# A change to a kernel

A Trainium2 kernel in raw Bass. Each change is traced through the code before it is run; then its result is given, and at the end why.

## The inputs

From the reference program:

~~~python
kernel_name = 'mk_prb_d1_jaxref_r8_c0a80e'
~~~

The reference program's inputs, by name, type and shape:

~~~text
L0_attn_x: float32 [8, 512, 128]
L0_attn_Wq: float32 [128, 128]
L0_attn_Wk: float32 [128, 128]
L0_attn_Wv: float32 [128, 128]
L0_attn_Wg: float32 [128, 128]
L0_attn_Wgt: float32 [128, 16]
L0_attn_Wo: float32 [128, 128]
L0_ffn_attn_norm_w: float32 [128]
L0_ffn_ffn_norm_w: float32 [128]
L0_ffn_qkv_w: float32 [128, 1536]
L0_ffn_qkv_b: float32 [1536]
L0_ffn_proj_w: float32 [1024, 128]
L0_ffn_proj_b: float32 [128]
L0_ffn_attn_sink: float32 [16]
L0_ffn_gate_w: float32 [128, 32]
L0_ffn_gate_b: float32 [32]
L0_ffn_W_up: float32 [32, 128, 256]
L0_ffn_W_down: float32 [32, 128, 128]
~~~

## The kernel

This version passes the check below. Parts that the changes do not touch are left out, as marked.

~~~python
from contextlib import ExitStack, contextmanager
import numpy as np
import concourse.bass as bass
from concourse import mybir
F32 = mybir.dt.float32
F32R = mybir.dt.float32r
BF16 = mybir.dt.bfloat16
I32 = mybir.dt.int32
U32 = mybir.dt.uint32
ALU = mybir.AluOpType
ACT = mybir.ActivationFunctionType
AXX = mybir.AxisListType.X
P = 128
B, T, D = 8, 512, 128
TB = T // P
NT = B * TB
LN_EPS = 1e-5
RMS_EPS_R = 1e-6
RMS_EPS_F = 1e-5
HR, DR = 16, 8
H, KV, DH = 16, 4, 64
HG = H // KV
NQ = H // 2
NCH = NQ + KV // 2
E, TOPK, DFF = 32, 4, 128
NBLK = (B * T * TOPK + E * (P - 1)) // P + 1
BPI = 40
NBLK = -(-NBLK // BPI) * BPI
SLOTS = NBLK * P
NEG = -1e30
NEG_R = -30000.0
def bc(ap, shape):
    return ap.to_broadcast(shape)
# ... lines 34 to 40 left out
    def wait(self, n=None):
        self.eng.wait_ge(self.sem, self.n if n is None else n)
@contextmanager
def semaphores(nc, names):
    with ExitStack() as ctx:
        s = {n: ctx.enter_context(nc.semaphore(n)) for n in names.split()}
        yield s
        for q in s.values():
            nc.gpsimd.sem_clear(q)
        nc.all_engine_barrier()
# ... lines 51 to 82 left out
            def _(act):
                n = 0
                for src, dst in ((a["qkv_b"][H * DH + KV * DH:], m.vb[:]), (a["proj_b"], m.projb[:]),
                                 (a["gate_b"], m.gateb[:]), (a["attn_sink"], m.sink[:])):
                    act.dma_start(dst, src.rearrange("(o n) -> o n", o=1).partition_broadcast(P)).then_inc(s["prepared"], 16)
                    n += 1
                act.wait_ge(s["prepared"], 16 * n)
            @block.gpsimd
            def _(pool):
                nc.gpsimd.memset(m.zero[:], 0.0).then_inc(s["zeroed"], 1)
# ... lines 93 to 95 left out
                own = Steps(dve, s2["own"])
# ... lines 97 to 117 left out
            def _(pe):
                pe.matmul(m.ps[:, 0, 0:NCH], m.swap_rows[:], m.qkb[:], start=True, stop=True).then_inc(s2["ident_bf"], 1)
            @block.scalar
            def _(act):
                act.wait_ge(s2["ident_bf"], 1)
                act.copy(m.qkb_swap[:], m.ps[:, 0, 0:NCH]).then_inc(s2["ident_bf"], 1)
                act.wait_ge(s2["ident_bf"], 2)
# ... lines 125 to 139 left out
                    own = Steps(dve, s["own"])
# ... lines 141 to 152 left out
                    nc.vector.tensor_scalar(m.ve[:, 12:12 + TB], m.ve[:, 8:8 + TB], RMS_EPS_F, None, ALU.add).then_inc(s["ms_ready"], 1)
# ... lines 154 to 168 left out
                def _(pool):
                    pool.wait_ge(s["ve_ready"], 1)
                    nc.gpsimd.tensor_tensor(m.r1[:, 0:TB], m.ve[:, 0:TB], m.minus_half[:, 0:TB], ALU.pow).then_inc(s["r1_ready"], 1)
                    pool.wait_ge(s["ms_ready"], 1)
                    nc.gpsimd.tensor_tensor(m.r2[:, 0:TB], m.ve[:, 12:12 + TB], m.minus_half[:, 0:TB], ALU.pow).then_inc(s["r2_ready"], 1)
                @block.tensor
                def _(pe):
                    for t in range(TB):
                        pe.wait_ge(s["xn_ready"], t + 1)
                        mm = pe.transpose(m.ps[:, 0, t * P:(t + 1) * P], m.xs[:, t, :], m.ident[:])
                    mm.then_inc(s["xn_T"], 1)
                    for t in range(TB):
                        pe.wait_ge(s["h_ready"], t + 1)
                        mm = pe.transpose(m.ps[:, 1, t * P:(t + 1) * P], m.hs[:, t, :], m.ident[:])
                    mm.then_inc(s["h_T"], 1)
                    pe.wait_ge(s["xT_ready"], 1)
                    for t in range(TB):
                        mm = pe.matmul(m.ps[:, 2, t * HR:(t + 1) * HR], m.xTs[:, t * P:(t + 1) * P], m.wgt[:], start=True, stop=True)
                    mm.then_inc(s["z_done"], 1)
                @block.scalar
                def _(act):
                    act.wait_ge(s["xn_T"], 1)
                    act.copy(m.xTs[:], m.ps[:, 0, :]).then_inc(s["xT_ready"], 1)
                    act.wait_ge(s["xT_ready"], 1)
                    act.copy(m.xT[:, bass.ds(b * T, T)], m.xTs[:]).then_inc(s["ev"], 1)
def gates(nc, m):
    with semaphores(nc, "dve e_ready l_ready g_ready bc_done rem_done tot_done exps parts_ready T_done T_free") as s:
        with nc.Block() as block:
            NC = NT * HR
# ... lines 198 to 207 left out
                nc.vector.tensor_scalar(m.gt[:], a1, 1.0 / 16.0, None, ALU.mult).then_inc(s["g_ready"], 1)
# ... lines 209 to 244 left out
            def _(act):
                a1, a2, a3 = big[:, 0:NC], big[:, NC:2 * NC], big[:, 2 * NC:3 * NC]
                act.wait_ge(s["dve"], 1)
                act.activation(a2, a1, ACT.Exp).then_inc(s["e_ready"], 1)
                act.wait_ge(s["e_ready"], 1)
                act.activation(a3, a2, ACT.Ln, bias=1.0).then_inc(s["l_ready"], 1)
                act.wait_ge(s["bc_done"], 1)
                act.wait_ge(s["parts_ready"], 1)
                act.activation(m.e_in[:], m.ps[:, 0, :], ACT.Exp).then_inc(s["exps"], 1)
                act.wait_ge(s["rem_done"], 1)
                act.activation(m.e_out[:], m.ps[:, 1, :], ACT.Exp).then_inc(s["exps"], 1)
                act.wait_ge(s["dve"], 7)
                act.activation(m.decay_tile_e[:], m.decay_tile[:], ACT.Exp).then_inc(s["exps"], 1)
TABLES = ["ident", "rope_cos", "rope_sin", "window", "future", "upto", "after", "before",
# ... lines 259 to 282 left out
def attention(nc, m):
    U = TB * KV
# ... lines 285 to 287 left out
    with nc.Fori(0, B) as b:
        with semaphores(nc, names) as s:
            S = [m.ps[:, 2 * i:2 * i + 2, :].rearrange("p k n -> p (k n)").rearrange("p (j w) -> p j w", j=HG) for i in range(2)]
# ... lines 291 to 401 left out
                            nc.vector.tensor_tensor(m.v[:, t + i, :], m.ps[:, 4 + t // 2, 256 * i:256 * i + 256], m.vb[:], ALU.add).then_inc(s["v_ready"], 1)
# ... lines 403 to 519 left out
                        nc.gpsimd.tensor_scalar(m.ms3[:, q:q + 1], m.ssq[:, q:q + 1], 1.0 / D, RMS_EPS_F, ALU.mult, ALU.add).then_inc(s["ms_ready"], 1)
# ... lines 521 to 526 left out
def routing(nc, m):
    TE = NT * E
    with semaphores(nc, "top own before_done count_done mask_ready exp_ready neg_ready pool") as s:
        onehot = [m.big[:, k * TE:(k + 1) * TE] for k in range(TOPK)]
        def t3(ap):
            return ap.rearrange("p (t e) -> p t e", e=E)
        with nc.Block() as block:
            @block.vector
            def _(dve):
                own = Steps(dve, s["own"])
# ... lines 537 to 601 left out
            def _(pe):
                pe.wait_ge(s["mask_ready"], 1)
                for i in range(2):
                    pe.matmul(m.ps[:, i, :], m.before_bf[:], m.chosen_bf[:, 512 * i:512 * i + 512], start=True, stop=True).then_inc(s["before_done"], 1)
                for i in range(2):
                    pe.matmul(m.ps[:, 2 + i, :], m.ones_bf[:], m.chosen_bf[:, 512 * i:512 * i + 512], start=True, stop=True).then_inc(s["count_done"], 1)
            @block.scalar
            def _(act):
                act.wait_ge(s["own"], 2 * NT + 8)
                nc.scalar.activation(m.gexp[:], m.gatew4[:], ACT.Exp).then_inc(s["exp_ready"], 1)
                act.wait_ge(s["exp_ready"], 1)
def retention(nc, m, a, half):
    names = ("in_ready q_proj k_proj v_proj g_proj squared eg_done ms_ready r_ready own own_gate qn_ready kn_ready v_ready g_ready q4_hi k4_hi "
             "q4_ready k4_ready qd_ready kd_ready TQ_done TK_done TD_done TQ_ev TK_ev TD_ev arg_done A_done D_ready At_ready "
             "o_done kv_done kvm_ready S_ready rhs_pool osq_done ms16_ready r16_ready on_ready og_ready TG_done TG_ev wo_done "
             "out_done copied rhs_ready added stored")
    U = TB * 4
    NCP = 3
    QB, KB, VB, GB = range(4)
    TQ, TK, OB, TD = range(4)
    ARG, SC = (4, 5), (6, 7)
    with ExitStack() as ctx:
        moved = m.moved
        turn_no = ctx.enter_context(nc.Fori(0, B // 2))
        b = turn_no + half * (B // 2)
        with semaphores(nc, names) as s, nc.Block() as block:
            def t3(ap, n=P):
                return ap.rearrange("p (t n) -> p t n", n=n)
            def heads(ap):
                return ap.rearrange("p (h d) -> p h d", d=DR)
            @block.tensor
            def _(pe):
                pe.wait_ge(s["in_ready"], 1)
                for bank, done in ((QB, "q_proj"), (KB, "k_proj"), (VB, "v_proj"), (GB, "g_proj")):
                    for t in range(TB):
                        mm = pe.matmul(m.ps[:, bank, t * P:(t + 1) * P], m.xTs[:, t * P:(t + 1) * P], m.wr[:, bank * P:(bank + 1) * P],
                                       start=True, stop=True)
                    mm.then_inc(s[done], 1)
                def turn(t):
                    if t == 0:
                        pe.wait_ge(s["q4_ready"], 1)
                        pe.wait_ge(s["qn_ready"], 1)
                    else:
                        pe.wait_ge(s["TQ_ev"], t)
                    for c in range(4):
                        mm = pe.transpose(m.ps[:, TQ, c * P:(c + 1) * P], m.q4[:, t, c * P:(c + 1) * P].bitcast(F32), m.ident[:])
                    mm.then_inc(s["TQ_done"], 1)
                    if t == 0:
                        pe.wait_ge(s["k4_ready"], 1)
                        pe.wait_ge(s["kn_ready"], 1)
                    else:
                        pe.wait_ge(s["TK_ev"], t)
                    for c in range(4):
                        mm = pe.transpose(m.ps[:, TK, c * P:(c + 1) * P], m.k4[:, t, c * P:(c + 1) * P].bitcast(F32), m.ident[:])
                    mm.then_inc(s["TK_done"], 1)
                def exponents(u):
                    t, hg = divmod(u, 4)
                    if u >= 2:
                        pe.wait_ge(s["D_ready"], u - 1)
                    if u % 8 == 0:
                        pe.wait_ge(s[("rhs_ready", "rhs_pool")[t // 2]], 1)
                    row = 64 * (t % 2)
                    pe.matmul(m.ps[:, ARG[u % 2], :], m.ident_bf[:], m.future_bf[:].rearrange("p j i -> p (j i)"), start=True, stop=False)
                    pe.matmul(m.ps[:, ARG[u % 2], :], m.argLs[row:row + 64, t // 2, :], m.argRx[row:row + 64, t // 2, hg:HR:4, :],
                              start=False, stop=True).then_inc(s["arg_done"], 1)
                def scores(u):
                    t, hg = divmod(u, 4)
                    if hg == 0:
                        pe.wait_ge(s["TQ_ev"], t + 1)
                        pe.wait_ge(s["TK_ev"], t + 1)
                    if u >= 2:
                        pe.wait_ge(s["At_ready"], u - 1)
# ... lines 674 to 677 left out
                def out_cross(t):
                    if t == 0:
                        pe.wait_ge(s["v_ready"], 1)
                    pe.wait_ge(s["S_ready"], t + 1)
                    pe.matmul(m.ps[:, OB, t * P:(t + 1) * P], m.qdT[:, t * P:(t + 1) * P], m.state[:], start=True, stop=False, skip_group_check=True)
                def out_intra(u):
                    t, hg = divmod(u, 4)
                    pe.wait_ge(s["At_ready"], u + 1)
                    for c in range(4):
                        h = 4 * c + hg
                        mm = pe.matmul(m.ps[:, OB, t * P + h * DR:t * P + (h + 1) * DR], m.At[:, u % NCP, c, :], m.vn[:, t * P + h * DR:t * P + (h + 1) * DR],
                                       start=False, stop=(h == HR - 1), skip_group_check=True)
                    mm.then_inc(s["o_done"], 1)
                def update(t):
                    if t >= 1:
                        pe.wait_ge(s["kvm_ready"], t)
                    pe.matmul(m.ps[:, TD, 0:P], m.kd[:, t * P:(t + 1) * P], m.vn[:, t * P:(t + 1) * P], start=True, stop=True).then_inc(s["kv_done"], 1)
                exponents(0)
                exponents(1)
                turn(0)
                pe.wait_ge(s["qd_ready"], 1)
                pe.wait_ge(s["g_ready"], 1)
                for t in range(TB):
                    mm = pe.transpose(m.ps[:, TD, t * P:(t + 1) * P], m.qd[:, t * P:(t + 1) * P], m.ident[:])
                mm.then_inc(s["TD_done"], 1)
                scores(0)
                scores(1)
                pe.wait_ge(s["kd_ready"], 1)
                pe.wait_ge(s["TD_ev"], 1)
                for u in range(U):
# ... lines 708 to 711 left out
                    if hg == 0:
                        out_cross(t)
                        if t + 1 < TB:
                            update(t)
                    if hg == 1 and t + 1 < TB:
                        turn(t + 1)
                    out_intra(u)
                pe.wait_ge(s["og_ready"], 1)
                for t in range(TB):
                    mm = pe.transpose(m.ps[:, TQ, t * P:(t + 1) * P], m.eg[:, t * P:(t + 1) * P], m.ident[:])
                mm.then_inc(s["TG_done"], 1)
                pe.wait_ge(s["TG_ev"], 1)
                for t in range(TB):
                    mm = pe.matmul(m.ps[:, TK, t * P:(t + 1) * P], m.qdT[:, t * P:(t + 1) * P], m.wo[:], start=True, stop=True)
                mm.then_inc(s["wo_done"], 1)
            @block.vector
            def _(dve):
                own = Steps(dve, s["own"])
                own(nc.vector.tensor_copy(m.argLs[:], m.argL[:, bass.ds(2 * b, 2), :].bitcast(F32)))
                nc.vector.tensor_tensor(m.argRx[:, 0, :, :], bc(m.argR[:, bass.ds(2 * b, 1), :].bitcast(F32), [P, HR, P]),
                                        bc(m.arg_head[:, :, None], [P, HR, P]), ALU.mult).then_inc(s["rhs_ready"], 1)
                own(nc.vector.tensor_copy(m.e_in_s[:], m.e_in[:, bass.ds(b * TB * HR, TB * HR)]))
                own(nc.vector.tensor_copy(m.e_out_s[:], m.e_out[:, bass.ds(b * TB * HR, TB * HR)]))
                own(nc.vector.tensor_copy(m.decay_s[:], m.decay_tile_e[:, bass.ds(b * TB, TB)]))
                nc.vector.memset(m.state[:], 0.0).then_inc(s["S_ready"], 1)
                own.wait()
                dve.wait_ge(s["squared"], 2 * TB)
                own(nc.vector.tensor_scalar(m.ms3[:, TB:3 * TB], m.ssq[:, TB:3 * TB], 1.0 / D, RMS_EPS_R, ALU.mult, ALU.add))
                dve.wait_ge(s["squared"], 3 * TB)
                nc.vector.tensor_scalar(m.ms3[:, 0:TB], m.ssq[:, 0:TB], float(DR) / D, DR * RMS_EPS_R, ALU.mult, ALU.add).then_inc(s["ms_ready"], 1)
                dve.wait_ge(s["eg_done"], 1)
                nc.vector.tensor_scalar(m.eg[:], m.eg[:], 1.0, None, ALU.add).then_inc(s["own_gate"], 1)
                dve.wait_ge(s["own_gate"], 1)
                nc.vector.reciprocal(m.sg[:], m.eg[:]).then_inc(s["own_gate"], 1)
                dve.wait_ge(s["own_gate"], 2)
                nc.vector.tensor_tensor(m.sg[:], m.ps[:, GB, :], m.sg[:], ALU.mult).then_inc(s["g_ready"], 1)
                dve.wait_ge(s["r_ready"], 1)
                for n, (bank, dst, done) in enumerate(((QB, m.qn, "qn_ready"), (KB, m.kn, "kn_ready"), (VB, m.vn, "v_ready"))):
                    nc.vector.tensor_tensor(t3(dst[:]), t3(m.ps[:, bank, :]), bc(m.rr[:, n * TB:(n + 1) * TB, None], [P, TB, P]), ALU.mult).then_inc(s[done], 1)
                q4 = m.q4[:].rearrange("p t (h r d) -> p (t h) r d", r=4, d=DR)
                k4 = m.k4[:].rearrange("p t (h r d) -> p (t h) r d", r=4, d=DR)
                qn, kn = heads(m.qn[:])[:, :, None, :], heads(m.kn[:])[:, :, None, :]
                both = [P, TB * HR, 2, DR]
                dve.wait_ge(s["q4_hi"], 1)
                nc.vector.tensor_tensor(q4[:, :, 1:4:2, :], bc(qn, both), q4[:, :, 0:4:2, :].bitcast(F32), ALU.subtract).then_inc(s["q4_ready"], 1)
                dve.wait_ge(s["k4_hi"], 1)
                nc.vector.tensor_tensor(k4[:, :, 2:4, :], bc(kn, both), k4[:, :, 0:2, :].bitcast(F32), ALU.subtract).then_inc(s["k4_ready"], 1)
                nc.vector.tensor_tensor(heads(m.qd[:]), heads(m.qn[:]), bc(m.e_in_s[:, :, None], [P, TB * HR, DR]), ALU.mult).then_inc(s["qd_ready"], 1)
                nc.vector.tensor_tensor(heads(m.kd[:]), heads(m.kn[:]), bc(m.e_out_s[:, :, None], [P, TB * HR, DR]), ALU.mult).then_inc(s["kd_ready"], 1)
                def k_turned(t):
                    dve.wait_ge(s["TK_done"], t + 1)
                    if t >= 2:
                        dve.wait_ge(s["A_done"], 4 * (t - 1))
                    nc.vector.tensor_copy(m.k4T[:, t % 2, :, :].rearrange("p c i -> p (c i)"), m.ps[:, TK, :]).then_inc(s["TK_ev"], 1)
                k_turned(0)
                for u in range(U):
                    t, hg = divmod(u, 4)
                    dve.wait_ge(s["A_done"], u + 1)
                    dve.wait_ge(s["D_ready"], u + 1)
                    if u >= NCP:
                        dve.wait_ge(s["o_done"], u - NCP + 1)
                    nc.vector.tensor_tensor(m.At[:, u % NCP, :, :].rearrange("p j i -> p (j i)"), m.ps[:, SC[u % 2], :],
                                            m.Dm[:, u % 2, :], ALU.mult).then_inc(s["At_ready"], 1)
                    if t + 1 < TB and hg == 1:
                        dve.wait_ge(s["kv_done"], t + 1)
                        nc.vector.tensor_tensor(m.kvm[:], m.ps[:, TD, 0:P], m.same_head[:], ALU.mult).then_inc(s["kvm_ready"], 1)
                        dve.wait_ge(s["kvm_ready"], t + 1)
                        dve.wait_ge(s["S_ready"], t + 1)
                        nc.vector.scalar_tensor_tensor(out=m.state[:], in0=m.state[:], scalar=m.decay_s[:, t:t + 1], in1=m.kvm[:],
                                                       op0=ALU.mult, op1=ALU.add).then_inc(s["S_ready"], 1)
                    if t + 1 < TB and hg == 2:
                        k_turned(t + 1)
                dve.wait_ge(s["osq_done"], 1)
                own(nc.vector.tensor_reduce(m.ms16[:], heads(m.sq[:]), AXX, ALU.add))
                own.wait()
                nc.vector.tensor_scalar(m.ms16[:], m.ms16[:], 1.0 / DR, RMS_EPS_R, ALU.mult, ALU.add).then_inc(s["ms16_ready"], 1)
                dve.wait_ge(s["r16_ready"], 1)
                nc.vector.tensor_tensor(heads(m.sq[:]), heads(m.ps[:, OB, :]), bc(m.r16[:, :, None], [P, TB * HR, DR]), ALU.mult).then_inc(s["on_ready"], 1)
                dve.wait_ge(s["on_ready"], 1)
                nc.vector.tensor_tensor(m.eg[:], m.sq[:], m.sg[:], ALU.mult).then_inc(s["og_ready"], 1)
                dve.wait_ge(s["wo_done"], 1)
                acc = m.acc[:, bass.ds(b * TB, TB), :]
                nc.vector.tensor_tensor(acc, t3(m.ps[:, TK, :]), acc, ALU.add).then_inc(s["out_done"], 1)
                if half == 1:
                    dve.wait_ge(s["copied"], 2)
                    dve.wait_ge(s["out_done"], 1)
                    n = 0
                    for t in range(2 * TB):
                        acc = m.acc[:, bass.ds(turn_no * 2 * TB + t, 1), :].rearrange("p a d -> p (a d)")
                        dve.wait_ge(moved[t], (turn_no + (1 + half * (B // 2))) * (16 * TOPK))
                        for k in range(TOPK):
                            if k >= 1:
                                dve.wait_ge(s["added"], n)
                            nc.vector.scalar_tensor_tensor(out=acc, in0=m.got[:, TOPK * t + k, :], scalar=m.gw_s[:, t, k:k + 1], in1=acc,
                                                           op0=ALU.mult, op1=ALU.add).then_inc(s["added"], 1)
                            n += 1
            @block.scalar
            def _(act):
                act.copy(m.xTs[:], m.xT[:, bass.ds(b * T, T)]).then_inc(s["in_ready"], 1)
                for n, (bank, done) in ((2, (VB, "v_proj")), (1, (KB, "k_proj")), (0, (QB, "q_proj"))):
                    act.wait_ge(s[done], 1)
                    for t in range(TB):
                        if n < 2:
                            act.wait_ge(s["squared"], (1 - n) * TB + t + 1)
                        nc.scalar.activation(m.sq[:, t * P:(t + 1) * P], m.ps[:, bank, t * P:(t + 1) * P], ACT.Square,
                                             accum_out=m.ssq[:, n * TB + t:n * TB + t + 1]).then_inc(s["squared"], 1)
                act.wait_ge(s["g_proj"], 1)
                nc.scalar.activation(m.eg[:], m.ps[:, GB, :], ACT.Exp, scale=-1.0).then_inc(s["eg_done"], 1)
                q4 = m.q4[:].rearrange("p t (h r d) -> p (t h) r d", r=4, d=DR)
                k4 = m.k4[:].rearrange("p t (h r d) -> p (t h) r d", r=4, d=DR)
                both = [P, TB * HR, 2, DR]
                act.wait_ge(s["qn_ready"], 1)
                nc.scalar.copy(q4[:, :, 0:4:2, :], bc(heads(m.qn[:])[:, :, None, :], both)).then_inc(s["q4_hi"], 1)
                act.wait_ge(s["kn_ready"], 1)
                nc.scalar.copy(k4[:, :, 0:2, :], bc(heads(m.kn[:])[:, :, None, :], both)).then_inc(s["k4_hi"], 1)
                def decay(u):
                    act.wait_ge(s["arg_done"], u + 1)
                    if u >= 2:
                        act.wait_ge(s["At_ready"], u - 1)
                    nc.scalar.activation(m.Dm[:, u % 2, :], m.ps[:, ARG[u % 2], :], ACT.Exp).then_inc(s["D_ready"], 1)
                def q_turned(t):
                    act.wait_ge(s["TQ_done"], t + 1)
                    if t >= 2:
                        act.wait_ge(s["A_done"], 4 * (t - 1))
                    nc.scalar.copy(m.q4T[:, t % 2, :, :].rearrange("p c i -> p (c i)"), m.ps[:, TQ, :]).then_inc(s["TQ_ev"], 1)
                decay(0)
                decay(1)
                q_turned(0)
                act.wait_ge(s["TD_done"], 1)
                nc.scalar.copy(m.qdT[:], m.ps[:, TD, :]).then_inc(s["TD_ev"], 1)
                for u in range(U):
                    if u + 2 < U:
                        decay(u + 2)
                    t, hg = divmod(u, 4)
                    if hg == 1 and t + 1 < TB:
                        q_turned(t + 1)
                act.wait_ge(s["o_done"], U)
                act.wait_ge(s["squared"], 3 * TB)
                nc.scalar.activation(m.sq[:], m.ps[:, OB, :], ACT.Square).then_inc(s["osq_done"], 1)
                act.wait_ge(s["TG_done"], 1)
                nc.scalar.copy(m.qdT[:], m.ps[:, TQ, :]).then_inc(s["TG_ev"], 1)
            @block.gpsimd
            def _(pool):
                two = bass.ds(turn_no * 2 * TB, 2 * TB)
                nc.gpsimd.tensor_copy(m.slot_s[:], m.slot[:, two, :]).then_inc(s["copied"], 1)
                if half == 0:
                    nc.gpsimd.tensor_copy(m.rows[:], m.h2[:, two, :]).then_inc(s["copied"], 1)
                else:
                    nc.gpsimd.tensor_copy(m.gw_s[:], m.gatew4[:, two, :]).then_inc(s["copied"], 1)
                pool.wait_ge(s["copied"], 2)
                pool.wait_ge(m.slots_cleared, 16 * 8)
                def move(t):
                    for k in range(TOPK):
                        slots = bass.IndirectOffsetOnAxis(ap=m.slot_s[:, t, k:k + 1], axis=0)
                        if half == 0:
                            ins = pool.indirect_dma_start(a["slots_x"][:, :], slots, m.rows[:, t, :], None)
                        else:
                            ins = pool.indirect_dma_start(m.got[:, TOPK * t + k, :], None, a["slots_y"][:, :], slots)
                        ins.then_inc(moved[t], 16)
                nc.gpsimd.tensor_tensor(m.argRx[:, 1, :, :], bc(m.argR[:, bass.ds(2 * b + 1, 1), :].bitcast(F32), [P, HR, P]),
                                        bc(m.arg_head[:, :, None], [P, HR, P]), ALU.mult).then_inc(s["rhs_pool"], 1)
                pool.wait_ge(s["ms_ready"], 1)
                pool.wait_ge(s["own"], 5)
                nc.gpsimd.tensor_tensor(m.rr[:], m.ms3[:], m.minus_half[:, 0:3 * TB], ALU.pow).then_inc(s["r_ready"], 1)
                for t in range(2 * TB):
                    move(t)
                pool.wait_ge(s["ms16_ready"], 1)
                nc.gpsimd.tensor_tensor(m.r16[:], m.ms16[:], m.minus_half[:], ALU.pow).then_inc(s["r16_ready"], 1)
                for t in range(2 * TB):
                    pool.wait_ge(moved[t], (turn_no + (1 + half * (B // 2))) * (16 * TOPK))
            if half == 1:
                @block.sync
                def _(sp):
                    sp.wait_ge(s["added"], 2 * TB * TOPK)
                    sp.dma_start(a["out"][bass.ds(turn_no * 2, 2), :, :].rearrange("a (t p) d -> p (a t) d", p=P),
                                 m.acc[:, bass.ds(turn_no * 2 * TB, 2 * TB), :]).then_inc(s["stored"], 16)
                    sp.wait_ge(s["stored"], 16)
def experts(nc, m, a):
    names = ("x_loaded_0 x_loaded_1 x_loaded_2 x_loaded_3 T_done xT_ready up_done silu_done a_ready TA_done aT_ready down_done y_ready "
             "y_stored_0 y_stored_1 y_stored_2 y_stored_3")
    Q = 4
    NQB = 4
    PAIRS = BPI // 2
    with nc.Fori(0, NBLK // BPI) as i:
        with semaphores(nc, names) as s:
            def dram(t, q):
                return t[bass.ds((i * (BPI // Q) + q) * (Q * P), Q * P), :].rearrange("(r p) n -> p r n", p=P)
# ... lines 899 to 919 left out
                    def turn(p):
                        q = p // 2
                        if p % 2 == 0:
                            pe.wait_ge(s[f"x_loaded_{q % NQB}"], 16 * (q // NQB + 1))
                        if p >= 2:
                            pe.wait_ge(s["xT_ready"], p - 1)
                        for r in range(2):
                            mm = pe.transpose(m.ps[:, p % 2, r * P:(r + 1) * P], m.xblk[:, q % NQB, 2 * (p % 2) + r, :], m.ident[:])
                        mm.then_inc(s["T_done"], 1)
# ... lines 929 to 1005 left out
def program(nc, a):
    with ExitStack() as whole:
        m = Memory(names=[])
        def sb(ctx, **shapes):
            for name, shape in shapes.items():
                dt = F32
                if isinstance(shape, tuple):
                    shape, dt = shape
                m[name] = ctx.enter_context(nc.sbuf_tensor(f"{name}_{len(m.names)}", [P] + shape, dt))
                m.names.append(name)
        m["ps"] = whole.enter_context(nc.psum_tensor("ps", [P, 8, 512], F32))
        m["slots_cleared"] = whole.enter_context(nc.semaphore("slots_cleared"))
        m["moved"] = [whole.enter_context(nc.semaphore(f"moved_{n}")) for n in range(2 * TB)]
        sb(whole, acc=[NT, D], xT=[NT * P], h2=[NT, D], wr=[512], wo=[D],
           ident=[P], ident_bf=([P], BF16), future_bf=([4, P], BF16), before_bf=([P], BF16), ones_bf=([P], BF16),
           same_head=[P], arg_head=[HR], minus_half=[TB * HR], tot_ones=[P],
# ... lines 1022 to 1041 left out
        sb(whole, wu=[E, 2 * DFF], wd=[E, D])
        with ExitStack() as c1:
# ... lines 1044 to 1046 left out
            with semaphores(nc, "tables down up scaled") as s, nc.Block() as block:
                @block.sync
                def _(sp):
                    for e0 in range(0, E, 8):
                        sp.dma_start(m.wu[:, e0:e0 + 8, :], a["W_up"][e0:e0 + 8].rearrange("e p f -> p e f")).then_inc(s["up"], 16)
                    for n, name in enumerate(ROUTING_TABLES):
                        row = a[name].rearrange("(o n) -> o n", o=1).partition_broadcast(P)
                        dst = m[name][:].rearrange("p a b -> p (a b)") if name == "upto_e" else m[name][:]
                        sp.dma_start(dst, row).then_inc(s["tables"], 16)
                    sp.wait_ge(s["tables"], 16 * len(ROUTING_TABLES))
                @block.scalar
                def _(act):
                    act.dma_start(m.wd[:], a["W_down"].rearrange("e p f -> p e f")).then_inc(s["down"], 16)
                    act.wait_ge(s["down"], 16)
                @block.vector
                def _(dve):
                    dve.wait_ge(s["up"], 16 * 4)
                    nc.vector.tensor_scalar(m.wu[:], m.wu[:], m.wn[:, 1:2], None, ALU.mult).then_inc(s["scaled"], 1)
                    dve.wait_ge(s["scaled"], 1)
            routing(nc, m)
        def retention_half(half):
            with ExitStack() as c1:
                sb(c1, state=[P], e_in_s=[TB * HR], e_out_s=[TB * HR], decay_s=[TB], argLs=([2, P], F32R), argRx=([2, HR, P], F32R),
                   sg=[T], eg=[T], qn=[T], kn=[T], vn=[T], qd=[T], kd=[T], q4=([TB, 512], F32R), k4=([TB, 512], F32R),
                   q4T=([2, 4, P], F32R), k4T=([2, 4, P], F32R), qdT=[T], At=[3, 4, P], Dm=[2, 512], kvm=[P], ms16=[TB * HR],
                   r16=[TB * HR], rr=[3 * TB], rows=[2 * TB, D], slot_s=([2 * TB, TOPK], I32), gw_s=[2 * TB, TOPK])
                retention(nc, m, a, half)
        retention_half(0)
        with ExitStack() as c1:
            sb(c1, xblk=[4, 4, D], yblk=[4, 4, D], xTb=[2, 2, P], sl=[2, 2, DFF], ab=[2, 2, DFF], aTb=[2, 2, P])
            experts(nc, m, a)
        m["got"] = m.h2
        retention_half(1)
ROUTING_TABLES = ["iota_e", "iota_blk", "iota_j", "upto_e"]
def routing_tables():
    e = np.arange(E)
    return {
# ... lines 1084 to 1088 left out
ATTN = ["x", "Wq", "Wk", "Wv", "Wg", "Wgt", "Wo"]
FFN = ["attn_norm_w", "ffn_norm_w", "qkv_w", "qkv_b", "proj_w", "proj_b", "attn_sink", "gate_w", "gate_b", "W_up", "W_down"]
def kernel(**inputs):
# ... lines 1092 to 1096 left out
    for name, value in given.items():
        v = np.ascontiguousarray(value)
        arrays[f"in_{name}"] = v
        aps[name] = nc.dram_tensor(f"in_{name}", v.shape, mybir.dt.from_np(v.dtype), kind="ExternalInput").ap()
    aps["slots_x"] = nc.dram_tensor("slots_x", (SLOTS, D), F32, kind="Internal").ap()
    aps["slots_y"] = nc.dram_tensor("slots_y", (SLOTS, D), F32, kind="Internal").ap()
    aps["out"] = nc.dram_tensor("out", (B, T, D), F32, kind="ExternalOutput").ap()
# ... lines 1104 to 1107 left out
~~~

## The check

Each version is built for the chip and then run in the instruction-level simulator with its race detector on. The run must end, and the outputs must be finite and agree with the reference within bounds. A version can fail by a data race, a semaphore race, a deadlock, NaN or inf, wrong values, a read of memory that it has not written, or a refusal by the build. The simulator fills memory that was never written with NaN and refuses most reads of bytes that still belong to an earlier tile. The race detector takes semaphore waits and drains, with what follows from them, as order. Queue order serves between TensorE's matmuls and transposes, except in the row-tile case below; on another engine it does not order a compute instruction's write after an earlier compute instruction's read, whatever the distance. It also counts as data races, when nothing orders them, two engines on one PSUM bank and 32-partition quadrant, reads included; two matmuls from different row tiles of one tiling mode into one bank and quadrant; and two Pool instructions in which different Q7 cores both read or both write the same 16 partitions, the cores being counted from each operand's start partition. A wait on an engine's compute instruction covers its earlier compute instructions. Most reads of SBUF or PSUM bytes last written under another tensor's name are refused, padding included.

## Change 1, to the kernel above

~~~diff
--- before.py
+++ after.py
@@ -611,15 +611,21 @@
                 nc.scalar.activation(m.gexp[:], m.gatew4[:], ACT.Exp).then_inc(s["exp_ready"], 1)
                 act.wait_ge(s["exp_ready"], 1)
 def retention(nc, m, a, half):
-    names = ("in_ready q_proj k_proj v_proj g_proj squared eg_done ms_ready r_ready own own_gate qn_ready kn_ready v_ready g_ready q4_hi k4_hi "
+    names = ("in_ready q_proj k_proj v_proj g_proj squared eg_done ms_ready ln_ready r_ready own own_gate v_ready g_ready "
              "q4_ready k4_ready qd_ready kd_ready TQ_done TK_done TD_done TQ_ev TK_ev TD_ev arg_done A_done D_ready At_ready "
-             "o_done kv_done kvm_ready S_ready rhs_pool osq_done ms16_ready r16_ready on_ready og_ready TG_done TG_ev wo_done "
-             "out_done copied rhs_ready added stored")
+             "oT_done oT_ev o_done o_ev kv_done kvm_ready state_ready S_ready rhs_pool osq_done ms16_ready r16_ready on_ready og_ready "
+             "TG_done TG_ev wo_done out_done copied rhs_ready added")
     U = TB * 4
     NCP = 3
     QB, KB, VB, GB = range(4)
-    TQ, TK, OB, TD = range(4)
+    TQ, TK, OT, TD = 0, 1, (2, 3), 3
     ARG, SC = (4, 5), (6, 7)
+    with semaphores(nc, "cleared") as s, nc.Block() as block:
+        @block.vector
+        def _(dve):
+            for n, pad in enumerate((m.q4, m.k4, m.state_x)):
+                nc.vector.memset(pad[:], 0.0).then_inc(s["cleared"], 1)
+            dve.wait_ge(s["cleared"], 3)
     with ExitStack() as ctx:
         moved = m.moved
         turn_no = ctx.enter_context(nc.Fori(0, B // 2))
@@ -640,19 +646,19 @@
                 def turn(t):
                     if t == 0:
                         pe.wait_ge(s["q4_ready"], 1)
-                        pe.wait_ge(s["qn_ready"], 1)
                     else:
-                        pe.wait_ge(s["TQ_ev"], t)
+                        pe.wait_ge(s["kvm_ready"], t)
                     for c in range(4):
-                        mm = pe.transpose(m.ps[:, TQ, c * P:(c + 1) * P], m.q4[:, t, c * P:(c + 1) * P].bitcast(F32), m.ident[:])
+                        mm = pe.transpose(m.ps[:, TQ, c * P:(c + 1) * P], m.q4[:, t, c * P:(c + 1) * P], m.ident[:])
                     mm.then_inc(s["TQ_done"], 1)
                     if t == 0:
                         pe.wait_ge(s["k4_ready"], 1)
-                        pe.wait_ge(s["kn_ready"], 1)
+                    elif t == 1:
+                        pe.wait_ge(s["TK_ev"], 1)
                     else:
-                        pe.wait_ge(s["TK_ev"], t)
+                        pe.wait_ge(s["o_ev"], t - 1)
                     for c in range(4):
-                        mm = pe.transpose(m.ps[:, TK, c * P:(c + 1) * P], m.k4[:, t, c * P:(c + 1) * P].bitcast(F32), m.ident[:])
+                        mm = pe.transpose(m.ps[:, TK, c * P:(c + 1) * P], m.k4[:, t, c * P:(c + 1) * P], m.ident[:])
                     mm.then_inc(s["TK_done"], 1)
                 def exponents(u):
                     t, hg = divmod(u, 4)
@@ -678,20 +684,31 @@
                 def out_cross(t):
                     if t == 0:
                         pe.wait_ge(s["v_ready"], 1)
-                    pe.wait_ge(s["S_ready"], t + 1)
-                    pe.matmul(m.ps[:, OB, t * P:(t + 1) * P], m.qdT[:, t * P:(t + 1) * P], m.state[:], start=True, stop=False, skip_group_check=True)
+                    if t >= 2:
+                        pe.wait_ge(s["oT_ev"], t - 1)
+                    pe.wait_ge(s["S_ready"], t)
+                    for hg in range(4):
+                        pe.matmul(m.ps[:, OT[t % 2], hg * P:(hg + 1) * P], m.state_x[:, hg, :, :].rearrange("p c e -> p (c e)"),
+                                  m.qdT[:, t * P:(t + 1) * P], start=True, stop=False, skip_group_check=True)
                 def out_intra(u):
                     t, hg = divmod(u, 4)
                     pe.wait_ge(s["At_ready"], u + 1)
                     for c in range(4):
-                        h = 4 * c + hg
-                        mm = pe.matmul(m.ps[:, OB, t * P + h * DR:t * P + (h + 1) * DR], m.At[:, u % NCP, c, :], m.vn[:, t * P + h * DR:t * P + (h + 1) * DR],
-                                       start=False, stop=(h == HR - 1), skip_group_check=True)
+                        v0 = t * P + (4 * c + hg) * DR
+                        mm = pe.matmul(m.ps[32 * c:32 * c + DR, OT[t % 2], hg * P:(hg + 1) * P], m.vn[:, v0:v0 + DR], m.At[:, u % NCP, c, :],
+                                       start=False, stop=(hg == 3), skip_group_check=True)
+                    mm.then_inc(s["oT_done"], 1)
+                def turn_back(t):
+                    pe.wait_ge(s["oT_ev"], t + 1)
+                    pe.wait_ge(s["TK_ev"], min(t + 2, TB))
+                    if t == TB - 1:
+                        pe.wait_ge(s["o_ev"], t)
+                    for hg in range(4):
+                        mm = pe.transpose(m.ps[:, TK, hg * P:(hg + 1) * P], m.oT[:, t % 2, hg * P:(hg + 1) * P], m.ident[:])
                     mm.then_inc(s["o_done"], 1)
                 def update(t):
-                    if t >= 1:
-                        pe.wait_ge(s["kvm_ready"], t)
-                    pe.matmul(m.ps[:, TD, 0:P], m.kd[:, t * P:(t + 1) * P], m.vn[:, t * P:(t + 1) * P], start=True, stop=True).then_inc(s["kv_done"], 1)
+                    pe.wait_ge(s["TQ_ev"], t + 1)
+                    pe.matmul(m.ps[:, TQ, 0:P], m.kd[:, t * P:(t + 1) * P], m.vn[:, t * P:(t + 1) * P], start=True, stop=True).then_inc(s["kv_done"], 1)
                 exponents(0)
                 exponents(1)
                 turn(0)
@@ -715,7 +732,10 @@
                             update(t)
                     if hg == 1 and t + 1 < TB:
                         turn(t + 1)
+                    if hg == 2 and t >= 1:
+                        turn_back(t - 1)
                     out_intra(u)
+                turn_back(TB - 1)
                 pe.wait_ge(s["og_ready"], 1)
                 for t in range(TB):
                     mm = pe.transpose(m.ps[:, TQ, t * P:(t + 1) * P], m.eg[:, t * P:(t + 1) * P], m.ident[:])
@@ -733,7 +753,8 @@
                 own(nc.vector.tensor_copy(m.e_in_s[:], m.e_in[:, bass.ds(b * TB * HR, TB * HR)]))
                 own(nc.vector.tensor_copy(m.e_out_s[:], m.e_out[:, bass.ds(b * TB * HR, TB * HR)]))
                 own(nc.vector.tensor_copy(m.decay_s[:], m.decay_tile_e[:, bass.ds(b * TB, TB)]))
-                nc.vector.memset(m.state[:], 0.0).then_inc(s["S_ready"], 1)
+                own(nc.vector.memset(m.state[:], 0.0))
+                own(nc.vector.memset(m.state_x[:, :, :, 0:DR], 0.0))
                 own.wait()
                 dve.wait_ge(s["squared"], 2 * TB)
                 own(nc.vector.tensor_scalar(m.ms3[:, TB:3 * TB], m.ssq[:, TB:3 * TB], 1.0 / D, RMS_EPS_R, ALU.mult, ALU.add))
@@ -746,65 +767,79 @@
                 dve.wait_ge(s["own_gate"], 2)
                 nc.vector.tensor_tensor(m.sg[:], m.ps[:, GB, :], m.sg[:], ALU.mult).then_inc(s["g_ready"], 1)
                 dve.wait_ge(s["r_ready"], 1)
-                for n, (bank, dst, done) in enumerate(((QB, m.qn, "qn_ready"), (KB, m.kn, "kn_ready"), (VB, m.vn, "v_ready"))):
-                    nc.vector.tensor_tensor(t3(dst[:]), t3(m.ps[:, bank, :]), bc(m.rr[:, n * TB:(n + 1) * TB, None], [P, TB, P]), ALU.mult).then_inc(s[done], 1)
-                q4 = m.q4[:].rearrange("p t (h r d) -> p (t h) r d", r=4, d=DR)
-                k4 = m.k4[:].rearrange("p t (h r d) -> p (t h) r d", r=4, d=DR)
-                qn, kn = heads(m.qn[:])[:, :, None, :], heads(m.kn[:])[:, :, None, :]
-                both = [P, TB * HR, 2, DR]
-                dve.wait_ge(s["q4_hi"], 1)
-                nc.vector.tensor_tensor(q4[:, :, 1:4:2, :], bc(qn, both), q4[:, :, 0:4:2, :].bitcast(F32), ALU.subtract).then_inc(s["q4_ready"], 1)
-                dve.wait_ge(s["k4_hi"], 1)
-                nc.vector.tensor_tensor(k4[:, :, 2:4, :], bc(kn, both), k4[:, :, 0:2, :].bitcast(F32), ALU.subtract).then_inc(s["k4_ready"], 1)
-                nc.vector.tensor_tensor(heads(m.qd[:]), heads(m.qn[:]), bc(m.e_in_s[:, :, None], [P, TB * HR, DR]), ALU.mult).then_inc(s["qd_ready"], 1)
-                nc.vector.tensor_tensor(heads(m.kd[:]), heads(m.kn[:]), bc(m.e_out_s[:, :, None], [P, TB * HR, DR]), ALU.mult).then_inc(s["kd_ready"], 1)
+                q4 = m.q4[:].rearrange("p t (h r d) -> p t h r d", r=4, d=DR)[:, :, :, 0, :]
+                k4 = m.k4[:].rearrange("p t (h r d) -> p t h r d", r=4, d=DR)[:, :, :, 0, :]
+                for n, (bank, dst, done) in enumerate(((QB, q4, "q4_ready"), (KB, k4, "k4_ready"),
+                                                       (VB, m.vn[:].rearrange("p (t h d) -> p t h d", t=TB, d=DR), "v_ready"))):
+                    nc.vector.tensor_tensor(dst, m.ps[:, bank, :].rearrange("p (t h d) -> p t h d", t=TB, d=DR),
+                                            bc(m.rr[:, n * TB:(n + 1) * TB, None, None], [P, TB, HR, DR]), ALU.mult).then_inc(s[done], 1)
+                dve.wait_ge(s["q4_ready"], 1)
+                nc.vector.tensor_tensor(heads(m.qd[:]), m.q4[:].rearrange("p t (h r d) -> p (t h) r d", r=4, d=DR)[:, :, 0, :],
+                                        bc(m.e_in_s[:, :, None], [P, TB * HR, DR]), ALU.mult).then_inc(s["qd_ready"], 1)
+                dve.wait_ge(s["k4_ready"], 1)
+                nc.vector.tensor_tensor(heads(m.kd[:]), m.k4[:].rearrange("p t (h r d) -> p (t h) r d", r=4, d=DR)[:, :, 0, :],
+                                        bc(m.e_out_s[:, :, None], [P, TB * HR, DR]), ALU.mult).then_inc(s["kd_ready"], 1)
                 def k_turned(t):
                     dve.wait_ge(s["TK_done"], t + 1)
                     if t >= 2:
                         dve.wait_ge(s["A_done"], 4 * (t - 1))
                     nc.vector.tensor_copy(m.k4T[:, t % 2, :, :].rearrange("p c i -> p (c i)"), m.ps[:, TK, :]).then_inc(s["TK_ev"], 1)
+                def add_choices(t):
+                    acc = m.acc[:, bass.ds(turn_no * 2 * TB + t, 1), :].rearrange("p a d -> p (a d)")
+                    dve.wait_ge(s["copied"], 2)
+                    dve.wait_ge(moved[t], (turn_no + (1 + B // 2)) * (16 * TOPK))
+                    for k in range(TOPK):
+                        if k >= 1:
+                            dve.wait_ge(s["added"], TOPK * t + k)
+                        nc.vector.scalar_tensor_tensor(out=acc, in0=m.got[:, TOPK * t + k, :], scalar=m.gw_s[:, t, k:k + 1], in1=acc,
+                                                       op0=ALU.mult, op1=ALU.add).then_inc(s["added"], 1)
+                def o_turned(t):
+                    dve.wait_ge(s["o_done"], t + 1)
+                    nc.vector.tensor_copy(m.o[:, t * P:(t + 1) * P].rearrange("p (c g e) -> p g c e", c=4, g=4),
+                                          m.ps[:, TK, :].rearrange("p (g c e) -> p g c e", g=4, c=4)[:, :, :, 0:DR]).then_inc(s["o_ev"], 1)
                 k_turned(0)
                 for u in range(U):
                     t, hg = divmod(u, 4)
                     dve.wait_ge(s["A_done"], u + 1)
                     dve.wait_ge(s["D_ready"], u + 1)
                     if u >= NCP:
-                        dve.wait_ge(s["o_done"], u - NCP + 1)
+                        dve.wait_ge(s["oT_done"], u - NCP + 1)
                     nc.vector.tensor_tensor(m.At[:, u % NCP, :, :].rearrange("p j i -> p (j i)"), m.ps[:, SC[u % 2], :],
                                             m.Dm[:, u % 2, :], ALU.mult).then_inc(s["At_ready"], 1)
                     if t + 1 < TB and hg == 1:
                         dve.wait_ge(s["kv_done"], t + 1)
                         nc.vector.tensor_tensor(m.kvm[:], m.ps[:, TD, 0:P], m.same_head[:], ALU.mult).then_inc(s["kvm_ready"], 1)
                         dve.wait_ge(s["kvm_ready"], t + 1)
-                        dve.wait_ge(s["S_ready"], t + 1)
+                        if t >= 1:
+                            dve.wait_ge(s["S_ready"], t)
                         nc.vector.scalar_tensor_tensor(out=m.state[:], in0=m.state[:], scalar=m.decay_s[:, t:t + 1], in1=m.kvm[:],
-                                                       op0=ALU.mult, op1=ALU.add).then_inc(s["S_ready"], 1)
+                                                       op0=ALU.mult, op1=ALU.add).then_inc(s["state_ready"], 1)
+                        dve.wait_ge(s["state_ready"], t + 1)
+                        dve.wait_ge(s["oT_done"], 4 * t + 1)
+                        nc.vector.tensor_copy(m.state_x[:, :, :, 0:DR], m.state[:].rearrange("p (c g e) -> p g c e", c=4, g=4)).then_inc(s["S_ready"], 1)
                     if t + 1 < TB and hg == 2:
                         k_turned(t + 1)
+                    if t >= 1 and hg == 3:
+                        o_turned(t - 1)
+                    if half == 1 and u >= 5 and u % 2 == 1:
+                        add_choices((u - 5) // 2)
+                o_turned(TB - 1)
                 dve.wait_ge(s["osq_done"], 1)
                 own(nc.vector.tensor_reduce(m.ms16[:], heads(m.sq[:]), AXX, ALU.add))
                 own.wait()
                 nc.vector.tensor_scalar(m.ms16[:], m.ms16[:], 1.0 / DR, RMS_EPS_R, ALU.mult, ALU.add).then_inc(s["ms16_ready"], 1)
                 dve.wait_ge(s["r16_ready"], 1)
-                nc.vector.tensor_tensor(heads(m.sq[:]), heads(m.ps[:, OB, :]), bc(m.r16[:, :, None], [P, TB * HR, DR]), ALU.mult).then_inc(s["on_ready"], 1)
+                nc.vector.tensor_tensor(heads(m.sq[:]), heads(m.o[:]), bc(m.r16[:, :, None], [P, TB * HR, DR]), ALU.mult).then_inc(s["on_ready"], 1)
                 dve.wait_ge(s["on_ready"], 1)
                 nc.vector.tensor_tensor(m.eg[:], m.sq[:], m.sg[:], ALU.mult).then_inc(s["og_ready"], 1)
+                if half == 1:
+                    add_choices(2 * TB - 2)
+                    add_choices(2 * TB - 1)
                 dve.wait_ge(s["wo_done"], 1)
+                if half == 1:
+                    dve.wait_ge(s["added"], 2 * TB * TOPK)
                 acc = m.acc[:, bass.ds(b * TB, TB), :]
                 nc.vector.tensor_tensor(acc, t3(m.ps[:, TK, :]), acc, ALU.add).then_inc(s["out_done"], 1)
-                if half == 1:
-                    dve.wait_ge(s["copied"], 2)
-                    dve.wait_ge(s["out_done"], 1)
-                    n = 0
-                    for t in range(2 * TB):
-                        acc = m.acc[:, bass.ds(turn_no * 2 * TB + t, 1), :].rearrange("p a d -> p (a d)")
-                        dve.wait_ge(moved[t], (turn_no + (1 + half * (B // 2))) * (16 * TOPK))
-                        for k in range(TOPK):
-                            if k >= 1:
-                                dve.wait_ge(s["added"], n)
-                            nc.vector.scalar_tensor_tensor(out=acc, in0=m.got[:, TOPK * t + k, :], scalar=m.gw_s[:, t, k:k + 1], in1=acc,
-                                                           op0=ALU.mult, op1=ALU.add).then_inc(s["added"], 1)
-                            n += 1
             @block.scalar
             def _(act):
                 act.copy(m.xTs[:], m.xT[:, bass.ds(b * T, T)]).then_inc(s["in_ready"], 1)
@@ -817,13 +852,10 @@
                                              accum_out=m.ssq[:, n * TB + t:n * TB + t + 1]).then_inc(s["squared"], 1)
                 act.wait_ge(s["g_proj"], 1)
                 nc.scalar.activation(m.eg[:], m.ps[:, GB, :], ACT.Exp, scale=-1.0).then_inc(s["eg_done"], 1)
-                q4 = m.q4[:].rearrange("p t (h r d) -> p (t h) r d", r=4, d=DR)
-                k4 = m.k4[:].rearrange("p t (h r d) -> p (t h) r d", r=4, d=DR)
-                both = [P, TB * HR, 2, DR]
-                act.wait_ge(s["qn_ready"], 1)
-                nc.scalar.copy(q4[:, :, 0:4:2, :], bc(heads(m.qn[:])[:, :, None, :], both)).then_inc(s["q4_hi"], 1)
-                act.wait_ge(s["kn_ready"], 1)
-                nc.scalar.copy(k4[:, :, 0:2, :], bc(heads(m.kn[:])[:, :, None, :], both)).then_inc(s["k4_hi"], 1)
+                act.wait_ge(s["ms_ready"], 1)
+                nc.scalar.activation(m.rr[:], m.ms3[:], ACT.Ln).then_inc(s["ln_ready"], 1)
+                act.wait_ge(s["ln_ready"], 1)
+                nc.scalar.activation(m.rr[:], m.rr[:], ACT.Exp, scale=-0.5).then_inc(s["r_ready"], 1)
                 def decay(u):
                     act.wait_ge(s["arg_done"], u + 1)
                     if u >= 2:
@@ -834,6 +866,11 @@
                     if t >= 2:
                         act.wait_ge(s["A_done"], 4 * (t - 1))
                     nc.scalar.copy(m.q4T[:, t % 2, :, :].rearrange("p c i -> p (c i)"), m.ps[:, TQ, :]).then_inc(s["TQ_ev"], 1)
+                def oT_out(t):
+                    act.wait_ge(s["oT_done"], 4 * (t + 1))
+                    if t >= 2:
+                        act.wait_ge(s["o_done"], t - 1)
+                    nc.scalar.copy(m.oT[:, t % 2, :], m.ps[:, OT[t % 2], :]).then_inc(s["oT_ev"], 1)
                 decay(0)
                 decay(1)
                 q_turned(0)
@@ -843,11 +880,18 @@
                     if u + 2 < U:
                         decay(u + 2)
                     t, hg = divmod(u, 4)
+                    if hg == 0 and t >= 1:
+                        oT_out(t - 1)
                     if hg == 1 and t + 1 < TB:
                         q_turned(t + 1)
-                act.wait_ge(s["o_done"], U)
+                oT_out(TB - 1)
+                act.wait_ge(s["o_ev"], TB)
                 act.wait_ge(s["squared"], 3 * TB)
-                nc.scalar.activation(m.sq[:], m.ps[:, OB, :], ACT.Square).then_inc(s["osq_done"], 1)
+                nc.scalar.activation(m.sq[:], m.o[:], ACT.Square).then_inc(s["osq_done"], 1)
+                act.wait_ge(s["ms16_ready"], 1)
+                nc.scalar.activation(m.r16[:], m.ms16[:], ACT.Ln).then_inc(s["ln_ready"], 1)
+                act.wait_ge(s["ln_ready"], 2)
+                nc.scalar.activation(m.r16[:], m.r16[:], ACT.Exp, scale=-0.5).then_inc(s["r16_ready"], 1)
                 act.wait_ge(s["TG_done"], 1)
                 nc.scalar.copy(m.qdT[:], m.ps[:, TQ, :]).then_inc(s["TG_ev"], 1)
             @block.gpsimd
@@ -870,22 +914,17 @@
                         ins.then_inc(moved[t], 16)
                 nc.gpsimd.tensor_tensor(m.argRx[:, 1, :, :], bc(m.argR[:, bass.ds(2 * b + 1, 1), :].bitcast(F32), [P, HR, P]),
                                         bc(m.arg_head[:, :, None], [P, HR, P]), ALU.mult).then_inc(s["rhs_pool"], 1)
-                pool.wait_ge(s["ms_ready"], 1)
-                pool.wait_ge(s["own"], 5)
-                nc.gpsimd.tensor_tensor(m.rr[:], m.ms3[:], m.minus_half[:, 0:3 * TB], ALU.pow).then_inc(s["r_ready"], 1)
                 for t in range(2 * TB):
                     move(t)
-                pool.wait_ge(s["ms16_ready"], 1)
-                nc.gpsimd.tensor_tensor(m.r16[:], m.ms16[:], m.minus_half[:], ALU.pow).then_inc(s["r16_ready"], 1)
                 for t in range(2 * TB):
                     pool.wait_ge(moved[t], (turn_no + (1 + half * (B // 2))) * (16 * TOPK))
             if half == 1:
                 @block.sync
                 def _(sp):
                     sp.wait_ge(s["added"], 2 * TB * TOPK)
+                    sp.wait_ge(s["out_done"], 1)
                     sp.dma_start(a["out"][bass.ds(turn_no * 2, 2), :, :].rearrange("a (t p) d -> p (a t) d", p=P),
-                                 m.acc[:, bass.ds(turn_no * 2 * TB, 2 * TB), :]).then_inc(s["stored"], 16)
-                    sp.wait_ge(s["stored"], 16)
+                                 m.acc[:, bass.ds(turn_no * 2 * TB, 2 * TB), :]).then_inc(m.stored, 16)
 def experts(nc, m, a):
     names = ("x_loaded_0 x_loaded_1 x_loaded_2 x_loaded_3 T_done xT_ready up_done silu_done a_ready TA_done aT_ready down_done y_ready "
              "y_stored_0 y_stored_1 y_stored_2 y_stored_3")
@@ -1015,6 +1054,7 @@
                 m.names.append(name)
         m["ps"] = whole.enter_context(nc.psum_tensor("ps", [P, 8, 512], F32))
         m["slots_cleared"] = whole.enter_context(nc.semaphore("slots_cleared"))
+        m["stored"] = whole.enter_context(nc.semaphore("stored"))
         m["moved"] = [whole.enter_context(nc.semaphore(f"moved_{n}")) for n in range(2 * TB)]
         sb(whole, acc=[NT, D], xT=[NT * P], h2=[NT, D], wr=[512], wo=[D],
            ident=[P], ident_bf=([P], BF16), future_bf=([4, P], BF16), before_bf=([P], BF16), ones_bf=([P], BF16),
@@ -1067,9 +1107,10 @@
         def retention_half(half):
             with ExitStack() as c1:
                 sb(c1, state=[P], e_in_s=[TB * HR], e_out_s=[TB * HR], decay_s=[TB], argLs=([2, P], F32R), argRx=([2, HR, P], F32R),
-                   sg=[T], eg=[T], qn=[T], kn=[T], vn=[T], qd=[T], kd=[T], q4=([TB, 512], F32R), k4=([TB, 512], F32R),
-                   q4T=([2, 4, P], F32R), k4T=([2, 4, P], F32R), qdT=[T], At=[3, 4, P], Dm=[2, 512], kvm=[P], ms16=[TB * HR],
+                   state_x=[4, 4, 32], sg=[T], eg=[T], vn=[T], qd=[T], kd=[T], q4=[TB, 512], k4=[TB, 512],
+                   q4T=[2, 4, P], k4T=[2, 4, P], qdT=[T], oT=[2, 512], At=[3, 4, P], Dm=[2, 512], kvm=[P], ms16=[TB * HR],
                    r16=[TB * HR], rr=[3 * TB], rows=[2 * TB, D], slot_s=([2 * TB, TOPK], I32), gw_s=[2 * TB, TOPK])
+                m["o"] = m.qd
                 retention(nc, m, a, half)
         retention_half(0)
         with ExitStack() as c1:
@@ -1077,6 +1118,10 @@
             experts(nc, m, a)
         m["got"] = m.h2
         retention_half(1)
+        with nc.Block() as block:
+            @block.sync
+            def _(sp):
+                sp.wait_ge(m.stored, 16 * (B // 2))
 ROUTING_TABLES = ["iota_e", "iota_blk", "iota_j", "upto_e"]
 def routing_tables():
     e = np.arange(E)
~~~

### Trace

1. The diff, in order.
 - Names: adds `ln_ready`, `oT_done`, `oT_ev`, `o_ev`, `state_ready`; drops `qn_ready`, `kn_ready`, `q4_hi`, `k4_hi`, `stored`.
 - Banks: `TQ, TK, OT, TD = 0, 1, (2, 3), 3`.
 - A new Block clears `q4`, `k4`, `state_x`.
 - `turn`: new waits (`kvm_ready`, `o_ev`), fp32 operands.
 - `out_cross`, `out_intra`: transposed output in `OT[t % 2]`. `turn_back` is new, into bank 1. `update` writes bank `TQ`.
 - PE loop: adds `turn_back`.
 - Vector: `q4`/`k4` written directly from PSUM; `add_choices`, `o_turned`, the `state_x` copy.
 - Scalar: Ln/Exp replace the Pool `pow`; `oT_out` is new.
 - Pool: the `pow` instructions go. Sync: store on `m.stored`, waited for at the end.
 - Allocations: `qn`, `kn` go; `state_x`, `oT` come; `o` is `qd`.

2. Clearing and normalisation. The three memsets finish before the Block ends, through `dve.wait_ge(s["cleared"], 3)`, and later writes touch only `r = 0` of `q4`/`k4` and columns `0:DR` of `state_x`, so the padding stays zero in every trip. Does the Scalar Ln see all of `ms3`? `ms_ready` sits on the second write of `ms3`, and a wait on it covers the `own` write before it. `ln_ready` then orders Ln before the in-place Exp, and `r_ready` orders the Vector reads. All closed.

3. Alias `m["o"] = m.qd`. `qd` is read by the `TD` transposes; `o` is first written in `o_turned(0)`, which waits for `o_done`, an increment of a later TensorE instruction. The tensor name is the same, so no foreign-name read arises. Settled.

4. First trips on bank 3. `GB = 3` is read by Scalar (`eg_done`) and Vector (`g_ready`); PE waits for `g_ready` before writing the `qd` transposes to `TD = 3`; Scalar copies them out and increments `TD_ev`; PE waits for it before the loop. At t=0 the output goes to `OT[0] = 2`, first written after `v_ready`, so the Vector read of `VB` is over. Ordered.

5. Where does the state product land? `update(t)` now has `pe.matmul(m.ps[:, TQ, 0:P], ...)`, bank 0. The Vector line is unchanged context: `nc.vector.tensor_tensor(m.kvm[:], m.ps[:, TD, 0:P], m.same_head[:], ALU.mult)`, bank 3. At t=0 it reads the leftover transposed `qd` instead of `kd^T vn`: finite, but the wrong data. So state is wrong from t=1 on. At t=0 nothing else is on bank 3: `kv_done` 1 follows `TD_ev`, and `out_cross(1)`, the next writer, waits for `S_ready` 1, which comes after this read.

6. The same read at t=1 (u=5). Bank 3 is now `OT[1]`. PE at u=4 issues `out_cross(1)` into bank 3, `update(1)` (`kv_done` becomes 2), then `out_intra(4)`, which writes `m.ps[32 * c:32 * c + DR, 3, 0:128]` for c = 0..3, touching all four quadrants. Vector at u=5 waits for `A_done` 6, `D_ready` 6 and `oT_done` u-3+1 = 3, writes At(5), waits for `kv_done` 2, then reads bank 3 columns 0:128 over all partitions. Does any of these cover `out_intra(4)`, whose increment is `oT_done` 5? `oT_done` 3 is `out_intra(2)`. `kv_done` 2 precedes `out_intra(4)` on PE. `scores(0)` and `scores(1)` precede the loop and `SC` has two banks, so `scores(5)` belongs to trip 3; the loop head is left out, but the prelude fixes this look-ahead, and `exponents(5)` likewise. The wait `oT_done >= 4 * t + 1` = 5 exists, but only after the kvm read, before the `state_x` copy. In the other direction, `out_intra(4)` waits only for `At_ready` 5, which is Vector's u=4 instruction. So a PE write and a Vector read meet on bank 3, even on the same bytes, with nothing ordering them. The Trainium skill's page "PSUM — Partial Sum Buffer" says such an access of one bank and quadrant by two engines is a collision, not arbitrated.

7. `out_cross` flags. Four matmuls with `start=True` go into one bank. By that same PSUM page each clears the written bits of the whole 2 KiB bank over its quadrants, so after hg=3 only columns 384..511 keep theirs. `out_intra` for hg = 0, 1, 2 with `start=False` then overwrites, and the cross term is lost for t >= 1: a second source of wrong values.

8. PE progress. At t=1, hg=1 (u=5) PE runs `turn(2)`: it waits for `kvm_ready` 2, transposes q, then waits for `o_ev` t-1 = 1. `o_ev` 1 comes from `o_turned(0)` at Vector u=7, which waits for `o_done` 1; that is incremented by `turn_back(0)`, issued by PE at `hg == 2 and t >= 1`, u=6, after `turn(2)`. PE waits on its own later instruction: a hang. It is reached only after `kvm_ready` 2, which is the completion of the very read in step 6, and `out_intra(4)` lies before `turn(2)` too.

9. Remaining places. Square reads `o` after `o_ev` 4. `oT_out(2)` waits for `o_done` 1 before overwriting `oT[0]`. `add_choices` runs t = 0..5 at u = 5, 7, .., 15, then 6 and 7, with `added` values 4t+k matching. The final `acc` add waits for all 32, and the store waits for `added` and `out_done`. The store of turn n and the next turn touch different `acc` slices; `m.stored` is waited for at 64 = 16·4. No new fault appears there.

10. Weighing. Three faults hold on every schedule: the unordered bank-3 pair at u=4/u=5 of the first trip of half 0, the hang in `turn(2)`, and wrong values. The two racing accesses must both come before the PE stall can take hold, since `turn(2)` needs `kvm_ready` 2 first; values would only be compared at the end. The forecast is a data race on PSUM bank 3 reported first, with the hang as the runner-up should the detector report only after the run.

Verdict before the run: it fails with a data race (chance of passing: 2 in 100).

### Result

The version failed with a data race.

~~~text
PsumBankConflict: PSUM bank conflict (core 0): DVE READ(ps) and the earlier PE WRITE(ps) both use PSUM bank 3, partitions 0-31, and nothing orders them: the earlier instruction is PE instruction #3297 and engine DVE is only synchronized with PE instructions through #3296.
Prior Instruction I-2504 :  PE Matmult wait:S[At_ready]>=5 out=[dt.float32@ps_set+1536:[[4096, 8], [1, 128]]] in=[dt.float32@At_125_set+512:[[1536, 128], [1, 128]], dt.float32@vn_116_set+128:[[512, 128], [1, 8]]] start_tensor_calc=False stop_tensor_calc=False tile_size=(128, 32) tile_position=(0, 0) 
Current Instruction I-2794 : DVE TensorTensor wait:S[kv_done]>=2 out=[dt.float32@kvm_127_set:[[128, 128], [1, 128]]] in=[dt.float32@ps_set+1536:[[4096, 128], [1, 128]], dt.float32@same_head_10_set:[[128, 128], [1, 128]]] op=AluOpType.mult  update:S[kvm_ready]++1
~~~

## Trying a fix

Steps 5 and 6 found it: I-2794 is the `kvm` product at `kv_done` 2, I-2504 the first matmul of `out_intra(4)`, #3297. The read must name `TQ`, where `update` writes. The `start` flags (step 7) and bank `TK` waits (step 8) need mending too.

~~~diff
--- before.py
+++ after.py
@@ -654,8 +654,8 @@
                     if t == 0:
                         pe.wait_ge(s["k4_ready"], 1)
-                    elif t == 1:
-                        pe.wait_ge(s["TK_ev"], 1)
+                    elif t <= 2:
+                        pe.wait_ge(s["TK_ev"], t)
                     else:
-                        pe.wait_ge(s["o_ev"], t - 1)
+                        pe.wait_ge(s["o_ev"], t - 2)
                     for c in range(4):
                         mm = pe.transpose(m.ps[:, TK, c * P:(c + 1) * P], m.k4[:, t, c * P:(c + 1) * P], m.ident[:])
@@ -690,5 +690,5 @@
                     for hg in range(4):
                         pe.matmul(m.ps[:, OT[t % 2], hg * P:(hg + 1) * P], m.state_x[:, hg, :, :].rearrange("p c e -> p (c e)"),
-                                  m.qdT[:, t * P:(t + 1) * P], start=True, stop=False, skip_group_check=True)
+                                  m.qdT[:, t * P:(t + 1) * P], start=(hg == 0), stop=False, skip_group_check=True)
                 def out_intra(u):
                     t, hg = divmod(u, 4)
@@ -701,6 +701,6 @@
                 def turn_back(t):
                     pe.wait_ge(s["oT_ev"], t + 1)
-                    pe.wait_ge(s["TK_ev"], min(t + 2, TB))
-                    if t == TB - 1:
+                    pe.wait_ge(s["TK_ev"], min(t + 3, TB))
+                    if t >= 1:
                         pe.wait_ge(s["o_ev"], t)
                     for hg in range(4):
@@ -809,5 +809,5 @@
                     if t + 1 < TB and hg == 1:
                         dve.wait_ge(s["kv_done"], t + 1)
-                        nc.vector.tensor_tensor(m.kvm[:], m.ps[:, TD, 0:P], m.same_head[:], ALU.mult).then_inc(s["kvm_ready"], 1)
+                        nc.vector.tensor_tensor(m.kvm[:], m.ps[:, TQ, 0:P], m.same_head[:], ALU.mult).then_inc(s["kvm_ready"], 1)
                         dve.wait_ge(s["kvm_ready"], t + 1)
                         if t >= 1:
~~~

`kv_done` and `kvm_ready` already fence the product in `TQ`. One `start` per bank keeps the cross terms. `turn(2)` needs `TK_ev` 2 and `turn(3)` `o_ev` 1, both produced earlier. `turn_back` waits for the k copy of the same trip and the previous `o_turned`, so bank `TK` alternates without a cycle. The left-out `scores` operands and loop head are the main risk, then a hidden value fault. Chance of passing: 81 in 100.

The patched version passed the check.

The passing run confirms that the product is read from `TQ`. It tests no hunk alone, so the `start` flags and the bank `TK` waits are not proven singly, and the patched version was not run on a chip. It cures the fault and keeps the banks, transposed output and loop places of the change. At t=1 the new `o_ev` wait in `turn_back` repeats one in `turn(3)`. At t=2 it adds no order either: `out_intra(12)` has already waited for `At_ready` 13, and Vector issues that instruction after `o_turned(1)`.

## Why change 1 failed

The deciding rule is in the check and in the Trainium skill's page "PSUM — Partial Sum Buffer": two engines may not use one bank and quadrant unordered. Before the change `update` wrote `TD`, the bank that `kvm` read, and in the loop the output had bank `OB` to itself. On a chip the page gives `PSUM_COLLISION` and wrong read data; even without overlap, the read takes the wrong bank.

The trace in hindsight. The forecast of a data race was right. Step 6 decided it: its order of the PE instructions is the one the message shows, and its inference about `scores(5)`, made with the loop head left out, agrees with Vector being ordered only up to the instruction before the conflicting one.

Step 5's wrong operand is mended in the patched version. Step 8's circular wait follows from printed lines; the failing run stopped before it, and the patched version no longer has it. As for step 7's loss of the cross term, the patched version sets `start` only for `hg == 0`, which is what the PSUM page asks for.

To carry over. When a result is moved to another PSUM bank and its old bank is given to a new use, check that each reader of the result names the new bank, and that every access to the old bank by another engine is ordered against the new use in the same quadrants, by a wait on one side or the other.
